# Redirecting superseded per-step state stores to a small rotating set of spare accumulator tiles so that the scalar engine can keep several stores in flight, with the scratch rows rearranged to make room

A Trainium2 kernel in raw Bass, reviewed for correctness before it was run.

## The reference

~~~python
import numpy as np
import jax
import jax.numpy as jnp
def _softmax(x, axis=-1):
    return jax.nn.softmax(x, axis=axis)
def _gelu(x):
    return jax.nn.gelu(x, approximate=True)
def _silu(x):
    return jax.nn.silu(x)
def _sigmoid(x):
    return jax.nn.sigmoid(x)
def _layernorm(x, axis=-1, eps=1e-05):
    m = jnp.mean(x, axis=axis, keepdims=True)
    v = jnp.var(x, axis=axis, keepdims=True)
    return (x - m) / jnp.sqrt(v + eps)
def _scatter_add(tgt, idx, src, axis=0):
    return tgt.at[idx].add(src)
def _segment_sum(src, seg, n):
    return jax.ops.segment_sum(src, seg, n)
kernel_name = 'mk_gnn_resnorm_d2_gnn_r8_7746ac'
def setup_inputs(seed: int=0):
    np.random.seed(seed)
    _w = jnp.asarray
    def _rec_inputs():
        import jax
        import jax.numpy as jnp
        _gk = jax.random.key(seed)
        x = -0.0002117 + 1 * jax.random.normal(jax.random.fold_in(_gk, 1), (12500, 256), jnp.float32)
        src = jax.random.randint(jax.random.fold_in(_gk, 2), (200000,), 0, 12500, jnp.int32)
        dst = jax.random.randint(jax.random.fold_in(_gk, 3), (200000,), 0, 12500, jnp.int32)
        _o = jnp.argsort(dst, stable=True)
        src = src[_o]
        dst = dst[_o]
        return (x, src, dst)
    x, src, dst = _rec_inputs()
    def _L0_gnn_setup():
        import jax, jax.numpy as jnp
        import numpy as np
        N, D_DIM, K, R = (12500, 256, 4, 16)
        E_RAND = 200000
        ETA, LAM, C = (0.5, 0.1, 0.5)
        key = jax.random.key(seed)
        k1, k2, k3, k4 = jax.random.split(key, 4)
        Z = jax.random.normal(k1, (N, D_DIM), jnp.float32)
        U = jax.random.normal(k2, (K, D_DIM, R), jnp.float32) / np.float32(np.sqrt(D_DIM))
        Dmat = jax.random.normal(k3, (D_DIM, D_DIM), jnp.float32) / np.float32(np.sqrt(D_DIM))
        head_w = jnp.ones((K,), jnp.float32) / K
        rnd = jax.random.randint(k4, (2, E_RAND), 0, N)
        loops = jnp.stack([jnp.arange(N), jnp.arange(N)])
        edge_index = jnp.concatenate([rnd, loops], axis=1)
        return {'Z': Z, 'U': U, 'Dmat': Dmat, 'head_w': head_w, 'edge_index': edge_index}
    _L0_gnn_all = _L0_gnn_setup()
    _L0_gnn_in = {k: v for k, v in _L0_gnn_all.items() if k in ('U', 'Dmat', 'head_w')}
    del _L0_gnn_all
    def _L1_gnn_setup():
        import jax, jax.numpy as jnp
        import numpy as np
        N, IN_CH, HEADS, OUT_CH, E = (6250, 256, 4, 64, 100000)
        key = jax.random.key(seed)
        k1, k2, k3, k4, k5 = jax.random.split(key, 5)
        x = jax.random.normal(k1, (N, IN_CH), dtype=jnp.float32)
        edge_index = jax.random.randint(k2, (2, E), 0, N, dtype=jnp.int64)
        bw = float(np.sqrt(6.0 / (IN_CH + HEADS * OUT_CH)))
        ba = float(np.sqrt(6.0 / (HEADS + OUT_CH)))
        weight = jax.random.uniform(k3, (IN_CH, HEADS * OUT_CH), jnp.float32, -bw, bw)
        attn_l = jax.random.uniform(k4, (HEADS, OUT_CH), jnp.float32, -ba, ba)
        attn_r = jax.random.uniform(k5, (HEADS, OUT_CH), jnp.float32, -ba, ba)
        return {'x': x, 'edge_index': edge_index, 'weight': weight, 'attn_l': attn_l, 'attn_r': attn_r}
    _L1_gnn_all = _L1_gnn_setup()
    _L1_gnn_in = {k: v for k, v in _L1_gnn_all.items() if k in ('weight', 'attn_l', 'attn_r')}
    del _L1_gnn_all
    return {'x': x, 'src': src, 'dst': dst, 'L0_gnn_U': _L0_gnn_in['U'], 'L0_gnn_Dmat': _L0_gnn_in['Dmat'], 'L0_gnn_head_w': _L0_gnn_in['head_w'], 'L1_gnn_weight': _L1_gnn_in['weight'], 'L1_gnn_attn_l': _L1_gnn_in['attn_l'], 'L1_gnn_attn_r': _L1_gnn_in['attn_r']}
def reference(x, src, dst, L0_gnn_U, L0_gnn_Dmat, L0_gnn_head_w, L1_gnn_weight, L1_gnn_attn_l, L1_gnn_attn_r):
    import jax
    import jax.numpy as jnp
    def _L0_gnn_ref(Z, U, Dmat, head_w, edge_index):
        import jax, jax.numpy as jnp
        import numpy as np
        N, D_DIM, K, R = (12500, 256, 4, 16)
        E_RAND = 200000
        ETA, LAM, C = (0.5, 0.1, 0.5)
        src, dst = (edge_index[0], edge_index[1])
        scale = np.float32(np.sqrt(R))
        ZU = jnp.einsum('nd,kdr->knr', Z, U)
        zs = ZU[:, src, :]
        zd = ZU[:, dst, :]
        logits = (zs * zd).sum(-1) / scale
        seg_max = jax.vmap(lambda l: jax.ops.segment_max(l, dst, num_segments=N))(logits)
        exp_l = jnp.exp(logits - seg_max[:, dst])
        seg_sum = jax.vmap(lambda e: jax.ops.segment_sum(e, dst, num_segments=N))(exp_l)
        alpha = exp_l / (seg_sum[:, dst] + 1e-16)
        weighted = alpha[..., None] * zs
        agg = jax.vmap(lambda w_: jax.ops.segment_sum(w_, dst, num_segments=N))(weighted)
        w = jax.nn.softmax(head_w)
        ssa = jnp.einsum('k,knr,kdr->nd', w, agg, U)
        Z_half = (1.0 - C) * Z + C * ssa
        DZ = Z_half @ Dmat.T
        residual = Z_half - DZ @ Dmat
        grad_step = Z_half + ETA * (residual @ Dmat)
        return jax.nn.relu(grad_step - ETA * LAM)
    def _L1_gnn_ref(x, edge_index, weight, attn_l, attn_r):
        import jax, jax.numpy as jnp
        import numpy as np
        N, IN_CH, HEADS, OUT_CH, E = (6250, 256, 4, 64, 100000)
        heads, out_ch = attn_l.shape
        n = x.shape[0]
        xt = jnp.matmul(x, weight).reshape(-1, heads, out_ch)
        row, col = (edge_index[0], edge_index[1])
        alpha_l = jnp.einsum('ehd,hd->eh', xt[row], attn_l)
        alpha_r = jnp.einsum('ehd,hd->eh', xt[col], attn_r)
        alpha = jax.nn.softmax(jax.nn.leaky_relu(alpha_l + alpha_r, 0.01), axis=1)
        tmp = jnp.einsum('nh,nhd->nd', alpha[:n], xt[col[:n]])
        out = jnp.broadcast_to(tmp[:, None, :], (n, heads, out_ch))
        return out.reshape(n, heads * out_ch)
    edge_index = jnp.stack([src, dst])
    x = _layernorm(x + _L0_gnn_ref(x, L0_gnn_U, L0_gnn_Dmat, L0_gnn_head_w, edge_index), axis=-1)
    x = _layernorm(x + _L1_gnn_ref(x, edge_index, L1_gnn_weight, L1_gnn_attn_l, L1_gnn_attn_r), axis=-1)
    return x
_drawn_inputs = setup_inputs
def setup_inputs(seed=0):
    import zlib
    import numpy as np
    out = dict(_drawn_inputs(seed))
    spreads = {'L0_gnn_head_w': (0.25, 0.6)}
    factors = {'L0_gnn_U': 2.913}
    for name, (base, spread) in spreads.items():
        noise = np.random.default_rng([zlib.crc32(name.encode()), seed]).standard_normal(out[name].shape)
        drawn = base * np.exp(spread * noise) if base else spread * noise
        out[name] = jnp.asarray(drawn.astype(out[name].dtype))
    for name, factor in factors.items():
        out[name] = (out[name] * factor).astype(out[name].dtype)
    return out
~~~

## The kernel before

This version passed the check below.

Parts that the change does not touch are left out, as marked.

~~~python
from contextlib import ExitStack
import numpy as np
import concourse.bass as bass
from concourse import mybir
from concourse.alu_op_type import AluOpType as ALU
F32 = mybir.dt.float32
I32 = mybir.dt.int32
BF16 = mybir.dt.bfloat16
ACT = mybir.ActivationFunctionType
AX_X = mybir.AxisListType.X
P = 128
N = 12500
E = 200000
D = 256
DC = D // P
K, R = 4, 16
KR = K * R
H, O = 4, 64
HO = H * O
NT = -(-N // P)
ET = -(-E // P)
LASTN = N - (NT - 1) * P
B = 32
S = -(-(ET + NT) // P) * P
SG = S // P
NB = S // B
G = 8
NG = B // G
Q = 4
ZP = 3
AW = KR + K
XW = HO + H
WW = XW + H
NEG = -1e30
PAD = P * (NT + 2)
ETA, LAM, EPS = 0.5, 0.1, 1e-5
T7 = 7
NG7 = NT // T7
DENSE_FIRST = 3
assert NT % (2 * T7) == 0 and S % (2 * B) == 0 and ET + NT <= S and E % P in (0, 64)
def spread(ap, axis, n):
    shape = list(ap.shape)
    shape[axis] = n
    return ap.broadcast_to(shape)
class Count:
# ... lines 46 to 55 left out
def program(nc, x, src, dst, u, dmat, head_w, weight, attn_l, attn_r, out):
    ctx = ExitStack()
    with ctx:
        def sb(name, shape, dt=F32):
            return ctx.enter_context(nc.sbuf_tensor(name, shape, dt))
        def sem(name):
            return ctx.enter_context(nc.semaphore(name))
        dst_rows = nc.dram_tensor("dst_rows", (S, P), I32).ap()
        src_rows = nc.dram_tensor("src_rows", (S, P), I32).ap()
        reset_rows = nc.dram_tensor("reset_rows", (S, P), F32).ap()
        z_table = nc.dram_tensor("z_table", (NT * P, KR), F32).ap()
        xT_store = nc.dram_tensor("xT_store", (NT, P, D), F32).ap()
        xt_table = nc.dram_tensor("xt_table", (NT * P, XW), F32).ap()
        al_table = nc.dram_tensor("al_table", (NT * P, H), F32).ap()
# ... lines 70 to 75 left out
            return a
        z3 = part((NT + 1) * ZP * KR // 2).bitcast(BF16).rearrange("p (t s c) -> p t s c", s=ZP, c=KR)
        zs = part(2 * B * AW).rearrange("p (h j c) -> p h j c", h=2, j=B)
        dslot = part(S)
        keep = part(S // 2).bitcast(BF16)
        shift = part(P)
        corner = part(P)
        oflat = arena[:, at[0]:at[0] + 4 * S]
        onehot = part(B * P).bitcast(BF16).rearrange("p (h j n) -> p h j n", h=2, j=B)
        onehotT = part(B * P // 2).bitcast(BF16).rearrange("p (j e) -> p j e", j=B)
        sums = part(AW * (B + 1)).rearrange("p (c j) -> p c j", c=AW)
        x1 = arena[:, :].rearrange("p (t d) -> p t d", d=D)
        diag = oflat[:, 0:S]
        ulast = oflat[:, S:2 * S]
        keeprow = ulast[0:1, :]
        junk = oflat[:, 2 * S:3 * S]
        dloc = oflat[:, 3 * S:4 * S].rearrange("p (g e) -> p g e", e=P)
        cont = diag.rearrange("p (g e) -> p g e", e=P)
        okrow = ulast.rearrange("p (g e) -> p g e", e=P)
        srcf = junk.rearrange("p (g e) -> p g e", e=P)
        acc = sb("acc", [P, NT + 1, AW])
        zf = acc[:, :, :].rearrange("p t c -> p (t c)")[:, 0:NT * KR].rearrange("p (t c) -> p t c", c=KR)
        xto = sb("xto", [P, 2, T7, WW])
        xto_flat = xto[:, :, :, :].rearrange("p h t c -> p (h t c)")
        dst_sb = xto_flat[:, 0:S].bitcast(I32).rearrange("p (g e) -> p g e", e=P)
        src_sb = xto_flat[:, S:2 * S].bitcast(I32).rearrange("p (g e) -> p g e", e=P)
        zs_flat = zs.rearrange("p h j c -> p (h j c)")
        dst_step = zs_flat[:, 0:S].bitcast(I32).rearrange("p (g e) -> p g e", e=P)
        src_step = zs_flat[:, S:2 * S].bitcast(I32).rearrange("p (g e) -> p g e", e=P)
        wparts = xto_flat[:, 0:B * ZP * AW // 2].bitcast(BF16).rearrange("p (j s c) -> p j s c", s=ZP, c=AW)
        sslot = sb("sslot", [P, S], I32)
        tspace = sb("tspace", [P, S], I32)
        trow = tspace[0:1, :]
        src1 = sb("src1", [P, P], I32)
        dst1 = sb("dst1", [P, P], I32)
        didx = sb("didx", [P, 2, B])
        sidx = sb("sidx", [P, 2, B], I32)
        ident = sb("ident", [P, P])
        ones = sb("ones", [P, P])
        iota_row = sb("iota_row", [P, P])
        iota_i = sb("iota_i", [P, P], I32)
        stepno_i = sb("stepno_i", [P, SG], I32)
        stepno = sb("stepno", [P, SG])
        pno = sb("pno", [P, 3])
        lastt_i = sb("lastt_i", [P, SG], I32)
        lastt = sb("lastt", [P, SG])
        istep = sb("istep", [P, SG])
        istep_i = sb("istep_i", [P, SG], I32)
        tstep = sb("tstep", [P, SG])
        tneg = sb("tneg", [P, SG])
        plast = sb("plast", [P, SG])
        rows = sb("rows", [1, 3, P])
        rmin = sb("rmin", [1, P])
        rnext = sb("rnext", [1, P])
        carry = sb("carry", [1, P + K])
        back = sb("back", [1, P])
        backx = sb("backx", [1, P])
        ratio = sb("ratio", [1, 2, K])
        inmin = sb("inmin", [P, 1])
        ccol = sb("ccol", [P, 1])
        dcol = sb("dcol", [P, 1])
        first_col = sb("first_col", [P, 2])
        fac = sb("fac", [P, K])
        ident_b = sb("ident_b", [P, P], BF16)
        iota_b = sb("iota_b", [P, P], BF16)
        xin = sb("xin", [P, 2, T7, D])
        xTb = sb("xTb", [P, 2, T7, D])
        xin_flat = xin[:, :, :, :].rearrange("p h t d -> p (h t d)")
# ... lines 144 to 160 left out
        wx = sb("wx", [P, DC, WW])
        attn = sb("attn", [1, 2 * HO])
        hw = sb("hw", [1, 3, K])
        hsum = sb("hsum", [1, 3])
        gs = sb("gs", [P, DC, D])
        mz = sb("mz", [P, DC, D])
        w3 = sb("w3", [KR, D])
        wtmp = gs
        rec = sb("rec", [P, 2, T7, K])
        agn = sb("agn", [P, 2, T7, KR])
        lastcol = sb("lastcol", [P, SG + 1])
        aT = [sslot[0:KR, 0:T7 * P].bitcast(F32), tspace[0:KR, 0:T7 * P].bitcast(F32)]
        stats = sb("stats", [P, T7, 6])
        mv = sb("mv", [P, 2, T7, 2])
        rstd = sb("rstd", [P, 2, T7, 3])
        x1T = sb("x1T", [P, 2, D])
        algat = sb("algat", [P, 2, T7, H])
        lg = sb("lg", [P, 2, T7, H])
        lmax = sb("lmax", [P, T7, 2])
        tmp = agn[:, 0, :, :]
        relu_bias = sb("relu_bias", [P, 1])
        psum = [ctx.enter_context(nc.psum_tensor(f"bank{i}", [P, 512], F32)) for i in range(8)]
        sum_ps = psum[0:2]
        tr_ps = [p[:, :].bitcast(BF16) for p in psum[2:4]]
        zd_ps = psum[4:6]
        mid_ps, row_ps = psum[6], psum[7]
        edges_in, u_in, weights_in = sem("edges_in"), sem("u_in"), sem("weights_in")
        rows_out, resets_out = sem("rows_out"), sem("resets_out")
        x_in = [sem(f"x_in{i}") for i in range(2)]
        z_rest = sem("z_rest")
        xT_out = [sem(f"xT_out{i}") for i in range(2)]
# ... lines 192 to 231 left out
        FULL = E // P
        HALF = E - FULL * P
# ... lines 234 to 238 left out
        def _(sp):
# ... lines 240 to 262 left out
            def dense_out(i, h):
                g = 2 * i + h
                sp.wait_ge(zu_copied, g + 1)
                sp.dma_start(rows_of(z_table, g * T7, T7), zf[:, bass.ds(g * T7, T7), :]).then_inc(z_out, 16)
                sp.dma_start(xT_store[bass.ds(g * T7, T7), :, :].rearrange("t p d -> p t d"), xTb[:, h, :, :]).then_inc(xT_out[h], 16)
            with nc.sync.Fori(0, NG7 // 2 - 2) as i:
                for h in range(2):
# ... lines 270 to 290 left out
            def load_xT(g, h):
                sp.dma_start(xTb[:, h, :, :], xT_store[bass.ds(g * T7, T7), :, :].rearrange("t p d -> p t d")).then_inc(xT_in[h], 16)
            def stage_loads(j, h, more_xT, more_x):
                if more_xT:
# ... lines 295 to 300 left out
                if more_x:
                    sp.wait_ge(y_added, (j + 1) * T7)
                    load_x(h, j + 2, x2_in)
            sp.wait_ge(state_stored, S)
            for h in range(2):
                load_xT(h, h)
# ... lines 307 to 318 left out
            with nc.sync.Fori(0, NG7 // 2 - 1) as i:
                for h in range(2):
                    g = 2 * i + h
                    sp.wait_ge(out_ready, g + 1)
                    sp.dma_start(rows_of(out, g * T7, T7), x1[:, bass.ds(g * T7, T7), :]).then_inc(out_sent[h], 16)
            sp.wait_ge(out_ready, NG7 - 1)
            g = NG7 - 2
            sp.dma_start(rows_of(out, g * T7, T7), x1[:, bass.ds(g * T7, T7), :]).then_inc(out_sent[0], 16)
            sp.wait_ge(out_ready, NG7)
            g = NG7 - 1
            sp.dma_start(rows_of(out, g * T7, T7 - 1), x1[:, g * T7:NT - 1, :]).then_inc(out_sent[1], 16)
            sp.dma_start(out[N - LASTN:N, :], x1[0:LASTN, NT - 1, :]).then_inc(out_sent[1], 16)
            sp.wait_ge(out_sent[0], 16 * (NG7 // 2))
            sp.wait_ge(out_sent[1], 16 * (NG7 // 2 + 1))
            sp.wait_ge(z_out, 16 * NG7)
        @block.gpsimd
        def _(pool):
            nc.gpsimd.iota(iota_i[:, :], [[1, P]], base=0, channel_multiplier=0).then_inc(iotas, 1)
            nc.gpsimd.iota(stepno_i[:, :], [[P, SG]], base=0, channel_multiplier=1).then_inc(iotas, 1)
            pool.wait_ge(walk_ready, 1)
            pool.wait_ge(rows_out, 32)
            for table, tile in ((dst_rows, dst_step), (src_rows, src_step)):
                for g in range(SG):
                    pool.indirect_dma_start(tile[:, g, :], None, table,
                                            bass.IndirectOffsetOnAxis(ap=istep_i[:, g:g + 1], axis=0)).then_inc(tiles_gathered, 16)
            pool.wait_ge(z_out, 16 * NG7)
            def gather_block(h, free):
                for g in range(NG):
                    if free is not None:
                        pool.wait_ge(parts_ready, free + g + 1)
                        nc.gpsimd.nop(nofuse=True)
                    for j in range(g * G, (g + 1) * G):
                        pool.indirect_dma_start(zs[:, h, j, 0:KR], None, z_table,
                                                bass.IndirectOffsetOnAxis(ap=sidx[:, h, j:j + 1], axis=0)).then_inc(gathered[h][g], 16)
            for b in range(2):
                pool.wait_ge(idx_ready, b + 1)
# ... lines 355 to 360 left out
            def normalise_sums(g, h):
                nc.gpsimd.tensor_tensor(agn[:, h, :, :].rearrange("p t (k r) -> p t k r", r=R),
                                        acc[:, bass.ds(g * T7, T7), 0:KR].rearrange("p t (k r) -> p t k r", r=R),
                                        spread(rec[:, h, :, :].rearrange("p t (k a) -> p t k a", a=1), 3, R), ALU.mult).then_inc(agn_ready, 1)
            def keep_rows(g, h):
                pool.wait_ge(x1_ready, (g + 1) * T7)
                nc.gpsimd.tensor_copy(x1[:, bass.ds(g * T7, T7), :], xTb[:, h, :, :]).then_inc(x1_kept, 1)
            for g in range(2):
                pool.wait_ge(rec_ready, g + 1)
# ... lines 370 to 381 left out
            for g in range(NG7):
# ... lines 383 to 385 left out
                for t in range(T7):
                    n = g * T7 + t
                    pool.indirect_dma_start(algat[:, h, t, :], None, al_table,
                                            bass.IndirectOffsetOnAxis(ap=src1[:, n:n + 1], axis=0)).then_inc(al_in[h], 16)
                    pool.indirect_dma_start(xto[:, h, t, 0:XW], None, xt_table,
                                            bass.IndirectOffsetOnAxis(ap=dst1[:, n:n + 1], axis=0)).then_inc(xg_in[h], 16)
        @block.vector
        def _(dve):
            vn = Count()
            PERIOD_STEPS = 3 + 10 + 3
            V = nc.vector
# ... lines 397 to 405 left out
            vn.next()
            dve.wait_ge(iotas, 2)
            V.tensor_copy(iota_b[:, :], iota_i[:, :])
            V.tensor_copy(iota_row[:, :], iota_i[:, :]).then_inc(v_step, 1)
# ... lines 410 to 413 left out
            V.tensor_scalar(pno[:, 1:2], stepno[:, 0:1], 1.0, None, ALU.add)
            V.tensor_scalar(pno[:, 2:3], stepno[:, 0:1], float(P - 1), None, ALU.subtract).then_inc(v_step, 1)
            dve.wait_ge(v_step, vn.next())
            V.tensor_scalar(ident[:, :], iota_row[:, :], pno[:, 0:1], None, ALU.is_equal)
# ... lines 418 to 423 left out
            dve.wait_ge(v_step, vn.next())
            V.tensor_tensor(lastt[:, :], lastt_i[:, :], stepno[:, :], ALU.add).then_inc(v_step, 1)
            dve.wait_ge(v_step, vn.next())
            for g in range(SG):
# ... lines 428 to 439 left out
            V.tensor_copy(istep_i[:, :], istep[:, :]).then_inc(walk_ready, 1)
            V.tensor_tensor(tstep[:, :], stepno[:, :], istep[:, :], ALU.subtract).then_inc(v_step, 1)
            dve.wait_ge(v_step, vn.next())
            V.tensor_scalar(tstep[:, :], tstep[:, :], float(NT), None, ALU.min).then_inc(v_step, 1)
            dve.wait_ge(v_step, vn.next())
            V.tensor_scalar(tneg[:, :], tstep[:, :], -float(P), None, ALU.mult).then_inc(v_step, 1)
            dve.wait_ge(v_step, vn.next())
            dve.wait_ge(tiles_gathered, 32 * SG)
# ... lines 448 to 456 left out
            dve.wait_ge(v_step, vn.next())
            V.scalar_tensor_tensor(okrow[:, :, :], dloc[:, :, :], float(P - 1), okrow[:, :, :], ALU.is_le, ALU.mult).then_inc(v_step, 1)
            dve.wait_ge(v_step, vn.next())
            dve.wait_ge(plast_ready, 1)
            V.tensor_copy(plast[:, :], psum[7][:, 0:SG]).then_inc(tab_read, 1)
            dve.wait_ge(tab_read, 1)
            V.tensor_tensor(cont[:, :, 1:P], dloc[:, :, 1:P], dloc[:, :, 0:P - 1], ALU.is_equal)
            V.tensor_tensor(cont[:, :, 0], dloc[:, :, 0], plast[:, :], ALU.is_equal).then_inc(v_step, 1)
            dve.wait_ge(v_step, vn.next())
            V.tensor_tensor(cont[:, :, :], cont[:, :, :], okrow[:, :, :], ALU.mult).then_inc(v_step, 1)
            dve.wait_ge(v_step, vn.next())
            V.tensor_scalar(cont[:, :, :], cont[:, :, :], 1.0, -NEG, ALU.subtract, ALU.mult).then_inc(reset_ready, 1)
            for n, table in enumerate((dslot, sslot, trow)):
                dve.wait_ge(tab_ps, n + 1)
                w = 1 if table is trow else P
                for g in range(0, SG, 4):
                    m = min(4, SG - g) * P
                    last = V.tensor_copy(table[0:w, g * P:g * P + m], psum[4 + g // 4][0:w, 0:m])
                last.then_inc(tab_read, 1)
            dve.wait_ge(tab_read, 4)
            V.memset(keeprow[0:1, 0:1], 0.0)
            V.tensor_tensor(keeprow[0:1, 1:S], trow[0:1, 1:S], trow[0:1, 0:S - 1], ALU.is_equal).then_inc(keeprow_ready, 1)
            for n in range(0, S, 512):
                m = min(512, S - n)
                dve.wait_ge(bcast_ready, 5 + n // 512)
                last = V.tensor_copy(keep[:, n:n + m], psum[4 + n // 512][:, 0:m])
            last.then_inc(tab_read, 1)
            for b in range(2):
                V.tensor_copy(sidx[:, b, :], sslot[:, b * B:(b + 1) * B]).then_inc(idx_ready, 1)
            V.tensor_copy(okrow[:, 0, :], dst_sb[:, 0, :])
            V.tensor_copy(okrow[:, 1, :], src_sb[:, 0, :]).then_inc(tab_read, 1)
            dve.wait_ge(tab_ps, 4)
            V.tensor_copy(dst1[:, :], psum[4][:, 0:P])
            V.tensor_copy(src1[:, :], psum[4][:, P:2 * P]).then_inc(tab_read, 1)
            dve.wait_ge(weights_in, 16 * 5)
            V.tensor_reduce(hsum[0:1, 0:1], hw[0:1, 0, :], AX_X, ALU.max).then_inc(v_step, 1)
            dve.wait_ge(v_step, vn.next())
            V.tensor_scalar(hw[0:1, 1, :], hw[0:1, 0, :], hsum[0:1, 0:1], None, ALU.subtract).then_inc(prep_read, 1)
            dve.wait_ge(prep_exp, 1)
            V.tensor_reduce(hsum[0:1, 1:2], hw[0:1, 2, :], AX_X, ALU.add).then_inc(v_step, 1)
            dve.wait_ge(v_step, vn.next())
            V.reciprocal(hsum[0:1, 2:3], hsum[0:1, 1:2]).then_inc(v_step, 1)
            dve.wait_ge(v_step, vn.next())
            V.tensor_scalar(hw[0:1, 1, :], hw[0:1, 2, :], hsum[0:1, 2:3], None, ALU.mult).then_inc(prep_read, 1)
            dve.wait_ge(prep_ps, 1)
            dve.wait_ge(zu_copied, NG7)
            V.tensor_copy(gs[:, :, :].rearrange("p c d -> p (c d)"), psum[4][:, :]).then_inc(prep_read, 1)
            V.tensor_tensor(ur[:, :, :, :].rearrange("p c k r -> p k c r"), ur[:, :, :, :].rearrange("p c k r -> p k c r"),
                            spread(spread(psum[5][:, 0:K].rearrange("p (k a b) -> p k a b", a=1, b=1), 2, DC), 3, R), ALU.mult).then_inc(prep_read, 1)
            dve.wait_ge(prep_ps, 2)
            V.tensor_tensor(mz[:, :, :].rearrange("p c d -> p (c d)"), dm[:, :, :].rearrange("p c d -> p (c d)"), psum[6][:, :], ALU.subtract).then_inc(v_step, 1)
            dve.wait_ge(v_step, vn.next())
            V.tensor_scalar(mz[:, :, :], mz[:, :, :], 0.5 * ETA, None, ALU.mult).then_inc(v_step, 1)
            dve.wait_ge(v_step, vn.next())
            for c in range(DC):
                blk = mz[:, c, c * P:(c + 1) * P]
                last = V.scalar_tensor_tensor(blk, ident[:, :], 0.5, blk, ALU.mult, ALU.add)
            last.then_inc(prep_read, 1)
            wv = wx[:, :, 0:HO].rearrange("p c (h o) -> p c h o", h=H)
            for n in range(2):
                V.tensor_tensor(wtmp[:, :, :].rearrange("p c (h o) -> p c h o", h=H), wv,
                                spread(psum[7][:, n * HO:(n + 1) * HO].rearrange("p (a h o) -> p a h o", a=1, h=H), 1, DC),
                                ALU.mult).then_inc(v_step, 1)
                dve.wait_ge(v_step, vn.next())
                V.tensor_reduce(wx[:, :, HO + n * H:HO + (n + 1) * H], wtmp[:, :, :].rearrange("p c (h o) -> p c h o", h=H),
                                AX_X, ALU.add).then_inc(v_step, 1)
                dve.wait_ge(v_step, vn.next())
            dve.wait_ge(prep_ps, 3)
            V.tensor_copy(w3[:, :], psum[4][0:KR, 0:D]).then_inc(prep_read, 1)
            dve.wait_ge(tab_read, 7)
            dve.wait_ge(resets_out, 16)
            dve.wait_ge(prep_read, 6)
            V.memset(sums[:, :, 0], 0.0)
            V.memset(keepf[:, :, 0], 0.0).then_inc(v_step, 1)
            dve.wait_ge(v_step, vn.next())
            dve.wait_ge(z_out, 16 * NG7)
            for h in range(2):
                dve.wait_ge(xT_out[h], 16 * (NG7 // 2))
            V.memset(resets[:, :, P:P + 1], 0.0).then_inc(v_step, 1)
            dve.wait_ge(v_step, vn.next())
            for s in range(2):
                for half in range(2):
                    ts = slice(half * NT // 2, (half + 1) * NT // 2)
                    dve.wait_ge(z_parts, 2 * s + half + 1)
                    to = zf[:, ts, :] if s == 0 else z3[:, ts, ZP - 1, :]
                    V.tensor_tensor(to, zf[:, ts, :], z3[:, ts, s, :], ALU.subtract).then_inc(z_rest, 1)
            def copy_indices(b, h):
                V.tensor_copy(didx[:, h, :], dslot[:, bass.ds(b * B, B)]).then_inc(v_step, 1)
                dve.wait_ge(v_step, vn.next())
            def make_onehot(b, h, g, reused):
# ... lines 547 to 551 left out
            def head_products(b, h, g, uses):
                dve.wait_ge(zd_ready, NG * b + g + 1)
                dve.wait_ge(gathered[h][g], 16 * G * uses)
                V.tensor_tensor(prod[:, :, :], zs[:, h, g * G:(g + 1) * G, 0:KR],
                                zd_ps[g % 2][:, :].rearrange("p (j c) -> p j c", j=G), ALU.mult).then_inc(zd_used, 1)
                dve.wait_ge(zd_used, NG * b + g + 1)
                last = V.tensor_reduce(logits[:, h, g * G * K:(g + 1) * G * K], prod[:, :, :].rearrange("p j (k r) -> p (j k) r", r=R),
# ... lines 559 to 564 left out
            def copy_next_indices(b, h):
                V.tensor_copy(sidx[:, h, :], sslot[:, bass.ds(b * B, B)]).then_inc(idx_ready, 1)
            def by_head(row, k):
                return row.rearrange("a (j k) -> a j k", k=K)[:, :, k]
            def scan_steps(b, first, last=False):
# ... lines 570 to 577 left out
                if not first:
                    dve.wait_ge(state_stored, B * b)
                V.tensor_tensor_scan(state.rearrange("p c j -> p (c j)"), keepf.rearrange("p c j -> p (c j)"),
                                     sums.rearrange("p c j -> p (c j)"), 0.0, ALU.mult, ALU.add).then_inc(scan_done, 1)
                if not last:
                    dve.wait_ge(scan_done, b + 1)
                    V.tensor_copy(sums[:, :, 0], state[:, :, B]).then_inc(v_step, 1)
                    dve.wait_ge(v_step, vn.next())
            def period(b, h, uses, reused=True, more_idx=True, more=True):
# ... lines 587 to 598 left out
                dve.wait_ge(lt_ready, b + 1)
                V.tensor_tensor_scan(fwd0, rs[:, 0:P], mid_ps[:, 0:P], NEG, ALU.add, ALU.max).then_inc(ends_ready, 1)
                if more:
                    copy_indices(b + 1, 1 - h)
# ... lines 603 to 607 left out
                V.tensor_tensor(rmin[0:1, :], rows[0:1, 1, :], rows[0:1, 2, :], ALU.min)
                V.tensor_tensor(rnext[0:1, 0:P - K], rows[0:1, 1, 0:P - K], rows[0:1, 2, K:P], ALU.add).then_inc(v_step, 1)
                dve.wait_ge(v_step, vn.next())
                for k in range(K):
# ... lines 612 to 735 left out
            def attend_group(i, h):
# ... lines 737 to 758 left out
                dve.wait_ge(v_step, vn.next())
                V.tensor_reduce(tmp[:, :, :], rowsg.rearrange("p t h o -> p t o h"), AX_X, ALU.add).then_inc(xg_used, 1)
                dve.wait_ge(xg_used, g + 1)
                for t in range(T7):
                    y = x1[:, bass.ds(g * T7 + t, 1), :].rearrange("p a (h o) -> p (a h) o", h=H)
                    V.tensor_tensor(y, y, spread(tmp[:, t:t + 1, :], 1, H), ALU.add).then_inc(v_step, 1)
                    dve.wait_ge(v_step, vn.next())
                    V.nop(nofuse=True)
                    V.bn_stats(stats[:, t, :], x1[:, bass.ds(g * T7 + t, 1), :].rearrange("p a d -> p (a d)")).then_inc(v_step, 1)
                    dve.wait_ge(v_step, vn.next())
                    V.nop(nofuse=True)
# ... lines 770 to 781 left out
        def _(pe):
            T = nc.tensor
# ... lines 784 to 825 left out
            T.matmul(psum[7][:, 0:SG], shift[:, :], lastcol[:, 1:SG + 1], start=True, stop=False)
            T.matmul(psum[7][:, 0:SG], corner[:, :], lastcol[:, 0:SG], start=False, stop=True).then_inc(plast_ready, 1)
            for n, table in enumerate((dloc, srcf)):
                pe.wait_ge(tab_read, n + 1)
                for g in range(SG):
                    last = T.transpose(psum[4 + g // 4][:, (g % 4) * P:(g % 4 + 1) * P], table[:, g, :], ident[:, :])
                last.then_inc(tab_ps, 1)
            pe.wait_ge(tab_read, 3)
            for g in range(SG):
                last = T.matmul(psum[4 + g // 4][0:1, (g % 4) * P:(g % 4 + 1) * P], tstep[:, g:g + 1], ident[:, :], start=True, stop=True)
            last.then_inc(tab_ps, 1)
            pe.wait_ge(keeprow_ready, 1)
            for n in range(0, S, 512):
                m = min(512, S - n)
                T.matmul(psum[4 + n // 512][:, 0:m], ones[0:1, :], keeprow[0:1, n:n + m], start=True, stop=True).then_inc(bcast_ready, 1)
            pe.wait_ge(tab_read, 6)
            T.transpose(psum[4][:, 0:P], okrow[:, 0, :], ident[:, :])
            T.transpose(psum[4][:, P:2 * P], okrow[:, 1, :], ident[:, :]).then_inc(tab_ps, 1)
            pe.wait_ge(weights_in, 16 * 5)
            pe.wait_ge(tab_read, 7)
            T.matmul(psum[7][:, :], ones[0:1, :], attn[0:1, :], start=True, stop=True)
            for a in range(DC):
                for c in range(DC):
                    T.matmul(psum[4][:, a * D:(a + 1) * D], dm[:, c, a * P:(a + 1) * P], dm[:, c, :], start=(c == 0), stop=(c == DC - 1))
            pe.wait_ge(prep_read, 2)
            T.matmul(psum[5][:, 0:K], ones[0:1, :], hw[0:1, 1, :], start=True, stop=True).then_inc(prep_ps, 1)
            pe.wait_ge(prep_read, 3)
            for a in range(DC):
                for c in range(DC):
                    last = T.matmul(psum[6][:, a * D:(a + 1) * D], gs[:, c, a * P:(a + 1) * P], dm[:, c, :], start=(c == 0), stop=(c == DC - 1))
            last.then_inc(prep_ps, 1)
            pe.wait_ge(prep_read, 5)
            for c in range(DC):
                last = T.matmul(psum[4][0:KR, 0:D], ur[:, c, :, :].rearrange("p k r -> p (k r)"), mz[:, c, :], start=(c == 0), stop=(c == DC - 1))
            last.then_inc(prep_ps, 1)
# ... lines 861 to 997 left out
        def _(act):
            A = nc.scalar
            def project(i, first):
                for m in range(2 * T7):
                    h, t, r = m // T7, m % T7, m % 2
                    g = 2 * i + h
                    if t == 0 and not first:
                        act.wait_ge(xT_out[h], 16 * i)
                    act.wait_ge(xt_ps, 2 * T7 * i + m + 1)
                    A.activation(xTb[:, h, t, :], psum[r][:, 0:D], ACT.Copy).then_inc(xt_copied, 1)
                    if t == T7 - 1:
                        act.wait_ge(zu_ps, g + 1)
                        A.activation(zf[:, bass.ds(g * T7, T7), :].rearrange("p t c -> p (t c)"), psum[2 + h][:, 0:T7 * KR],
                                     ACT.Copy).then_inc(zu_copied, 1)
            project(0, True)
            with nc.scalar.Fori(1, NG7 // 2) as i:
                project(i, False)
            act.wait_ge(prep_read, 1)
            A.activation(hw[0:1, 2, :], hw[0:1, 1, :], ACT.Exp).then_inc(prep_exp, 1)
            for s in range(2):
                for half in range(2):
                    ts = slice(half * NT // 2, (half + 1) * NT // 2)
                    if s == 1:
                        act.wait_ge(z_rest, half + 1)
                    else:
                        act.wait_ge(zu_copied, NG7)
                    A.activation(z3[:, ts, s, :], zf[:, ts, :], ACT.Copy).then_inc(z_parts, 1)
            def store_states(b, g):
                _, tiles = nc.values_load_multi_w_load_instructions(
                    trow[0:1, bass.ds(b * B + g * G, G)], engines=[mybir.EngineType.Activation], min_val=0, max_val=NT,
                    skip_runtime_bounds_check_because="the vector engine has clamped the node tile")
                if g == 0:
                    act.wait_ge(scan_done, b + 1)
                for u in range(g * G, (g + 1) * G):
                    if u > 0 or not (type(b) is int and b == 0):
                        act.wait_ge(state_stored, B * b + u)
                    A.activation(acc[:, bass.ds(tiles[u % G], 1), :].rearrange("p a c -> p (a c)"), state[:, :, 1 + u], ACT.Copy
                                 ).then_inc(state_stored, 1)
            def copy_onehots(b, h, g):
                if not (type(b) is int and b == 0):
                    act.wait_ge(zd_ready, NG * (b - 1) + g + 1)
                act.wait_ge(oneT_ps, NG * b + g + 1)
                if g == 0:
                    A.activation(first_col[:, h:h + 1], tr_ps[0][:, 0:1], ACT.Copy)
                A.activation(onehotT[:, g * G:(g + 1) * G, :].rearrange("p j e -> p (j e)"), tr_ps[g % 2][:, :], ACT.Copy).then_inc(oneT_ready, 1)
            def copy_sums(b, first):
                if not first:
                    act.wait_ge(scan_done, b)
                A.activation(keepf[:, :, 1:B + 1], spread(keep[:, bass.ds(b * B, B)].rearrange("p (a j) -> p a j", a=1), 1, AW),
                             ACT.Copy).then_inc(keep_ready, 1)
                for q in range(B // Q):
                    act.wait_ge(sums_ps, (B // Q) * b + q + 1)
                    A.activation(sums[:, :, 1 + q * Q:1 + (q + 1) * Q].rearrange("p c j -> p j c"),
                                 sum_ps[q % 2][:, 0:Q * AW].rearrange("p (j c) -> p j c", c=AW), ACT.Copy).then_inc(sums_copied, 1)
            def period(b, h, more=True):
                first = type(b) is int and b == 0
# ... lines 1054 to 1062 left out
                if more:
                    copy_onehots(b + 1, 1 - h, 2)
                act.wait_ge(x_ready, b + 1)
                A.activation(eexp, xexp, ACT.Exp, scale=float(R) ** -0.5).then_inc(e_ready, 1)
                A.activation(ratio[0:1, 1, :], ratio[0:1, 0, :], ACT.Exp, scale=float(R) ** -0.5).then_inc(ratio_ready, 1)
                if more:
                    copy_onehots(b + 1, 1 - h, 3)
                if not first:
                    act.wait_ge(sums_ps, (B // Q) * b)
                for s, made, rounded in ((0, weighted, hi_ready), (1, rest_ready, mid_ready)):
                    for g in range(NG):
                        js = slice(g * G, (g + 1) * G)
                        act.wait_ge(made, NG * b + g + 1)
                        A.activation(wparts[:, js, s, :], zs[:, h, js, :], ACT.Copy).then_inc(rounded, 1)
                copy_sums(b, first)
                if not first:
                    store_states(b - 1, 0)
                    store_states(b - 1, 1)
            act.wait_ge(tab_read, 7)
            for g in range(NG):
                copy_onehots(0, 0, g)
            period(0, 0)
            period(1, 1)
            with nc.scalar.Fori(1, NB // 2 - 1) as i:
                for h in range(2):
                    period(2 * i + h, h)
            period(NB - 2, 0)
            period(NB - 1, 1, more=False)
            for b, g in ((NB - 2, 2), (NB - 2, 3), (NB - 1, 0), (NB - 1, 1), (NB - 1, 2), (NB - 1, 3)):
                store_states(b, g)
            def root(h, g, variance, ready):
                act.wait_ge(variance, g + 1)
                A.activation(rstd[:, h, :, 0], rstd[:, h, :, 2], ACT.Sqrt).then_inc(ready, 1)
            def normalise(h, g, t, done):
                y = x1[:, bass.ds(g * T7 + t, 1), :].rearrange("p a d -> p (a d)")
                A.activation(y, y, ACT.Identity, bias=rstd[:, h, t, 1:2], scale=rstd[:, h, t, 0:1]).then_inc(done, 1)
            def relu_tile(g, h, t):
                act.wait_ge(y_ps, g * T7 + t + 1)
                A.activation(xTb[:, h, t, :], psum[2 + (h + t) % 2][:, 0:D], ACT.Relu, bias=relu_bias[:, :]).then_inc(relu_done, 1)
            def norm_tile(h, t):
                y = xTb[:, h, t, :]
                A.activation(y, y, ACT.Identity, bias=rstd[:, h, t, 1:2], scale=rstd[:, h, t, 0:1]).then_inc(x1_ready, 1)
            def stage(j, h, dense, tables, reuse):
                if tables:
                    root(1 - h, j - 1, var_ready, rstd_ready)
                    act.wait_ge(nb_ready, j)
                for t in range(DENSE_FIRST):
                    if dense:
# ... lines 1111 to 1114 left out
                if tables:
                    if reuse is not None:
                        act.wait_ge(table_out[1 - h], 32 * reuse)
                    for t in range(T7):
                        act.wait_ge(xt1_ps, (j - 1) * T7 + t + 1)
                        A.activation(xto[:, 1 - h, t, :], psum[6 + (1 - h + t) % 2][:, 0:WW], ACT.Copy).then_inc(xt1_copied, 1)
                if dense:
# ... lines 1122 to 1131 left out
            with nc.scalar.Fori(0, NG7 // 2) as i:
                for h in range(2):
                    g = 2 * i + h
                    act.wait_ge(lg_ready, g + 1)
                    A.activation(lg[:, h, :, :], lg[:, h, :, :], ACT.Exp).then_inc(lg_exp, 1)
                    root(h, g, var2_ready, rstd2_ready)
                    act.wait_ge(nb2_ready, g + 1)
                    for t in range(T7 - 1):
                        y = x1[:, bass.ds(g * T7 + t, 1), :].rearrange("p a d -> p (a d)")
                        A.activation(y, y, ACT.Identity, bias=rstd[:, h, t, 1:2], scale=rstd[:, h, t, 0:1])
                    normalise(h, g, T7 - 1, out_ready)
_INS = ["x", "src", "dst", "L0_gnn_U", "L0_gnn_Dmat", "L0_gnn_head_w", "L1_gnn_weight", "L1_gnn_attn_l", "L1_gnn_attn_r"]
def kernel(**inputs):
# ... lines 1145 to 1148 left out
    for name in _INS:
        a = np.ascontiguousarray(inputs[name])
        arrays[f"in_{name}"] = a
        args.append(nc.dram_tensor(f"in_{name}", a.shape, mybir.dt.from_np(a.dtype), kind="ExternalInput").ap())
    out = nc.dram_tensor("out_0", (N, D), F32, kind="ExternalOutput").ap()
# ... lines 1154 to 1157 left out
~~~

## The change

In the edge walk, the scalar engine stores one state per step into the `acc` tile of that step, and every store waits for the one before it because neighbouring steps often share a tile. Only the last store of a run of equal tiles matters. The change therefore builds a second row of store addresses, `arow`, in which every store that the next step of the same block supersedes goes to one of `NSPARE` spare tiles, in rotation. Within a block, stores then wait only for the store four places back, and `rows` and `rmin` move into `x1T` to pay for the larger `acc`.

~~~diff
--- before.py
+++ after.py
@@ -26,8 +26,9 @@
 NB = S // B
 G = 8
 NG = B // G
 Q = 4
+NSPARE = 4
 ZP = 3
 AW = KR + K
 XW = HO + H
 WW = XW + H
@@ -87,14 +88,16 @@
         x1 = arena[:, :].rearrange("p (t d) -> p t d", d=D)
         diag = oflat[:, 0:S]
         ulast = oflat[:, S:2 * S]
         keeprow = ulast[0:1, :]
+        spare = oflat[0:1, 2 * S:3 * S]
+        arowf = oflat[0:1, 3 * S:4 * S]
         junk = oflat[:, 2 * S:3 * S]
         dloc = oflat[:, 3 * S:4 * S].rearrange("p (g e) -> p g e", e=P)
         cont = diag.rearrange("p (g e) -> p g e", e=P)
         okrow = ulast.rearrange("p (g e) -> p g e", e=P)
         srcf = junk.rearrange("p (g e) -> p g e", e=P)
-        acc = sb("acc", [P, NT + 1, AW])
+        acc = sb("acc", [P, NT + 1 + NSPARE, AW])
         zf = acc[:, :, :].rearrange("p t c -> p (t c)")[:, 0:NT * KR].rearrange("p (t c) -> p t c", c=KR)
         xto = sb("xto", [P, 2, T7, WW])
         xto_flat = xto[:, :, :, :].rearrange("p h t c -> p (h t c)")
         dst_sb = xto_flat[:, 0:S].bitcast(I32).rearrange("p (g e) -> p g e", e=P)
@@ -105,8 +108,9 @@
         wparts = xto_flat[:, 0:B * ZP * AW // 2].bitcast(BF16).rearrange("p (j s c) -> p j s c", s=ZP, c=AW)
         sslot = sb("sslot", [P, S], I32)
         tspace = sb("tspace", [P, S], I32)
         trow = tspace[0:1, :]
+        arow = tspace[32:33, :]
         src1 = sb("src1", [P, P], I32)
         dst1 = sb("dst1", [P, P], I32)
         didx = sb("didx", [P, 2, B])
         sidx = sb("sidx", [P, 2, B], I32)
@@ -123,10 +127,12 @@
         istep_i = sb("istep_i", [P, SG], I32)
         tstep = sb("tstep", [P, SG])
         tneg = sb("tneg", [P, SG])
         plast = sb("plast", [P, SG])
-        rows = sb("rows", [1, 3, P])
-        rmin = sb("rmin", [1, P])
+        x1T = sb("x1T", [P, 2, D])
+        x1T_row = x1T[0:1, :, :].rearrange("a r d -> a (r d)")
+        rows = x1T_row[:, 0:3 * P].rearrange("a (n q) -> a n q", q=P)
+        rmin = x1T_row[:, 3 * P:4 * P]
         rnext = sb("rnext", [1, P])
         carry = sb("carry", [1, P + K])
         back = sb("back", [1, P])
         backx = sb("backx", [1, P])
@@ -172,9 +178,8 @@
         aT = [sslot[0:KR, 0:T7 * P].bitcast(F32), tspace[0:KR, 0:T7 * P].bitcast(F32)]
         stats = sb("stats", [P, T7, 6])
         mv = sb("mv", [P, 2, T7, 2])
         rstd = sb("rstd", [P, 2, T7, 3])
-        x1T = sb("x1T", [P, 2, D])
         algat = sb("algat", [P, 2, T7, H])
         lg = sb("lg", [P, 2, T7, H])
         lmax = sb("lmax", [P, T7, 2])
         tmp = agn[:, 0, :, :]
@@ -334,8 +339,9 @@
         @block.gpsimd
         def _(pool):
             nc.gpsimd.iota(iota_i[:, :], [[1, P]], base=0, channel_multiplier=0).then_inc(iotas, 1)
             nc.gpsimd.iota(stepno_i[:, :], [[P, SG]], base=0, channel_multiplier=1).then_inc(iotas, 1)
+            nc.gpsimd.iota(arow, [[0, S // NSPARE], [1, NSPARE]], base=NT + 1, channel_multiplier=0).then_inc(iotas, 1)
             pool.wait_ge(walk_ready, 1)
             pool.wait_ge(rows_out, 32)
             for table, tile in ((dst_rows, dst_step), (src_rows, src_step)):
                 for g in range(SG):
@@ -480,8 +486,22 @@
                 m = min(512, S - n)
                 dve.wait_ge(bcast_ready, 5 + n // 512)
                 last = V.tensor_copy(keep[:, n:n + m], psum[4 + n // 512][:, 0:m])
             last.then_inc(tab_read, 1)
+            dve.wait_ge(iotas, 3)
+            V.tensor_copy(spare, arow)
+            V.tensor_copy(arowf, trow).then_inc(v_step, 1)
+            stays = keeprow.rearrange("a (b j) -> a b j", j=B)
+            here = arowf.rearrange("a (b j) -> a b j", j=B)[:, :, 0:B - 1]
+            other = spare.rearrange("a (b j) -> a b j", j=B)[:, :, 0:B - 1]
+            dve.wait_ge(v_step, vn.next())
+            V.tensor_tensor(other, other, here, ALU.subtract).then_inc(v_step, 1)
+            dve.wait_ge(v_step, vn.next())
+            V.tensor_tensor(other, other, stays[:, :, 1:B], ALU.mult).then_inc(v_step, 1)
+            dve.wait_ge(v_step, vn.next())
+            V.tensor_tensor(here, here, other, ALU.add).then_inc(v_step, 1)
+            dve.wait_ge(v_step, vn.next())
+            V.tensor_copy(arow, arowf).then_inc(tab_read, 1)
             for b in range(2):
                 V.tensor_copy(sidx[:, b, :], sslot[:, b * B:(b + 1) * B]).then_inc(idx_ready, 1)
             V.tensor_copy(okrow[:, 0, :], dst_sb[:, 0, :])
             V.tensor_copy(okrow[:, 1, :], src_sb[:, 0, :]).then_inc(tab_read, 1)
@@ -522,9 +542,9 @@
                                 AX_X, ALU.add).then_inc(v_step, 1)
                 dve.wait_ge(v_step, vn.next())
             dve.wait_ge(prep_ps, 3)
             V.tensor_copy(w3[:, :], psum[4][0:KR, 0:D]).then_inc(prep_read, 1)
-            dve.wait_ge(tab_read, 7)
+            dve.wait_ge(tab_read, 8)
             dve.wait_ge(resets_out, 16)
             dve.wait_ge(prep_read, 6)
             V.memset(sums[:, :, 0], 0.0)
             V.memset(keepf[:, :, 0], 0.0).then_inc(v_step, 1)
@@ -837,13 +857,13 @@
             pe.wait_ge(keeprow_ready, 1)
             for n in range(0, S, 512):
                 m = min(512, S - n)
                 T.matmul(psum[4 + n // 512][:, 0:m], ones[0:1, :], keeprow[0:1, n:n + m], start=True, stop=True).then_inc(bcast_ready, 1)
-            pe.wait_ge(tab_read, 6)
+            pe.wait_ge(tab_read, 7)
             T.transpose(psum[4][:, 0:P], okrow[:, 0, :], ident[:, :])
             T.transpose(psum[4][:, P:2 * P], okrow[:, 1, :], ident[:, :]).then_inc(tab_ps, 1)
             pe.wait_ge(weights_in, 16 * 5)
-            pe.wait_ge(tab_read, 7)
+            pe.wait_ge(tab_read, 8)
             T.matmul(psum[7][:, :], ones[0:1, :], attn[0:1, :], start=True, stop=True)
             for a in range(DC):
                 for c in range(DC):
                     T.matmul(psum[4][:, a * D:(a + 1) * D], dm[:, c, a * P:(a + 1) * P], dm[:, c, :], start=(c == 0), stop=(c == DC - 1))
@@ -1023,15 +1043,17 @@
                         act.wait_ge(zu_copied, NG7)
                     A.activation(z3[:, ts, s, :], zf[:, ts, :], ACT.Copy).then_inc(z_parts, 1)
             def store_states(b, g):
                 _, tiles = nc.values_load_multi_w_load_instructions(
-                    trow[0:1, bass.ds(b * B + g * G, G)], engines=[mybir.EngineType.Activation], min_val=0, max_val=NT,
+                    arow[0:1, bass.ds(b * B + g * G, G)], engines=[mybir.EngineType.Activation], min_val=0, max_val=NT + NSPARE,
                     skip_runtime_bounds_check_because="the vector engine has clamped the node tile")
                 if g == 0:
                     act.wait_ge(scan_done, b + 1)
+                    if not (type(b) is int and b == 0):
+                        act.wait_ge(state_stored, B * b)
                 for u in range(g * G, (g + 1) * G):
-                    if u > 0 or not (type(b) is int and b == 0):
-                        act.wait_ge(state_stored, B * b + u)
+                    if u >= NSPARE:
+                        act.wait_ge(state_stored, B * b + u - NSPARE + 1)
                     A.activation(acc[:, bass.ds(tiles[u % G], 1), :].rearrange("p a c -> p (a c)"), state[:, :, 1 + u], ACT.Copy
                                  ).then_inc(state_stored, 1)
             def copy_onehots(b, h, g):
                 if not (type(b) is int and b == 0):
@@ -1077,9 +1099,9 @@
                 copy_sums(b, first)
                 if not first:
                     store_states(b - 1, 0)
                     store_states(b - 1, 1)
-            act.wait_ge(tab_read, 7)
+            act.wait_ge(tab_read, 8)
             for g in range(NG):
                 copy_onehots(0, 0, g)
             period(0, 0)
             period(1, 1)
~~~

## The check

The check is the build for the chip, then a run in the instruction-level simulator with its race detector on. The run must end, and the outputs must be finite and agree with the reference within bounds. The ways it can end:

A. it passes
B. a data race: two accesses to the same memory (SBUF, PSUM or DRAM) that nothing orders, a PSUM bank conflict among them
C. a semaphore race: a wait that different increments can meet, or an increment or clear that is not ordered with a wait and can change what the wait sees
D. deadlock or hang: instructions wait on each other for ever, whether the build finds the cycle, the simulator stops, or the run times out
E. NaN or inf turns up in an output or on the way
F. wrong values: finite, but they differ from the reference by more than the check allows
G. a read of memory that was never written or still holds another tile's data, or an access out of bounds
H. the build refuses the kernel: no space, an operand or instruction that the hardware rules do not allow, or a check of the builder such as low-precision accumulation
I. the chip stops the program with an error

## The review, before the run

Constants: NT = 98, S = 1664, B = 32, NB = 52, NSPARE = 4.

**WAW between stores in `acc` (highest risk).**
- `arow` starts as 99 + t % 4. The three vector ops compute `here + (spare - here) * stays`, with `stays[:, :, 1:B]` against `here` 0..B-2. Step t is thus diverted when `trow[t+1] == trow[t]` in the same block. The last step of a block keeps its real tile.
- `tstep` is step number minus consumed edge tiles, clamped to NT, and should rise by 0 or 1 per step. Equal tiles are then contiguous, and a real tile is written at most once per block.
- For `u >= NSPARE` the wait is B*b + u - 3, so store u-4, the previous owner of the spare slot, has finished. Any four neighbouring steps use distinct slots.
- At `g == 0` the wait for B*b drains the previous block. This covers u = 0..3 and a run that continues into the next block. Block 0 has no predecessor.
- The last store of each run still reaches its real tile.

**Bounds.** `acc` has 103 tiles, the largest index is 102, and `max_val=NT + NSPARE` is 102. The spares begin at float 99*68 = 6732, past the end of `zf` at 6272.

**`state_stored`.** There is still one increment per step, 1664 in all, so SP's wait for S and the scan's wait for B*b hold. Several increments may now be in flight, all from in-order ACT. `hi_ready` already runs ahead of its waits the same way.

**`tab_read`.** The increments are plast 1, tables 2–4, keep 5, `arow` 6, `okrow` 7, `dst1`/`src1` 8. PE's waits become 7 and 8, ACT's 8 and DVE's 8. Waits 1–4 precede the new increment. A wait on 6 or 7 in lines not shown would be off by one, but every visible one was moved.

**`iotas`.** Pool issues the third iota before `pool.wait_ge(walk_ready, 1)`, so there is no cycle. DVE's early wait for 2 still covers the first two in-order iotas.

**`spare` and `arowf`** reuse partition 0 of `junk`/`srcf` and `dloc`. PE's transposes of both ended at `tab_ps` 1 and 2, which DVE has waited for. The next owners are `onehot`, `onehotT` and `sums`. DVE and ACT reach them after `tab_read` 8.

**`keeprow`.** It is read after the `bcast_ready` waits, so its write is complete. `V.tensor_copy(okrow[:, 0, :], ...)` overwrites it only after the multiply's `v_step` wait. The unsignalled `spare` copy precedes the signalled `arowf` copy on one queue, an existing pattern here.

**`arow` on partition 32 of `tspace`.** ACT's register loads follow `act.wait_ge(tab_read, 8)`. `aT[1]` also covers partition 32, but is written only in the dense stage after all states are stored, as with `trow`. The copies between partitions 32 and 0 have one input each. The hang rule on the Trainium skill's VectorE page needs two SBUF inputs in different quadrants. Every two-input op here stays on partition 0.

**`rows` and `rmin` in `x1T`.** 3*128 + 128 = 512 floats, exactly one row of `[2, D]`. The scan phase uses them. `x1T` is needed only for normalised rows, which depend on the last stored states. No visible line touches it earlier.

**Space.** `acc` grows 1088 bytes per partition; `rows` and `rmin` free 2048.

**Numerics.** Integers up to 102 are exact in fp32 and survive the cast to int32.

**Build.** The iota pattern is [[0, 416], [1, 4]], 1664 elements onto a flat [1, 1664] output. The counts agree, but a shape check could object. A register load from partition 32 is also new.

Least trust: the `arow` row itself, meaning the flat iota output, the partition-32 register load and the one-step shift of `stays`. The shift works out by index; the other two look legal.

A 82%, B 6%, C 2%, D 2%, E 1%, F 3%, G 1%, H 3%, I 0%
Forecast: A.

## The result

The version failed with a data race.

~~~text
RaceCondition: Serialization hazard (Pool instruction with Q7 core 2 writing SBUF partitions 32-47 then Pool instruction with Q7 core 0 writing SBUF partitions 32-47): the earlier instruction is Pool instruction #7 and engine Pool is only synchronized with Pool instructions through #4 when the current instruction issues; two Q7 cores both reading, or both writing, the same 16 SBUF partitions at the same time can corrupt data and hang the Pool engine (seen on trn2 hardware). Make the Pool engine wait for the earlier instruction's completion before it issues the current one.
Earlier instruction:
I-380 :  PL Iota out=[dt.int32@stepno_i_set:[[13, 128], [1, 13]]] pattern=[[128, 13]] base=0 channel_multiplier=1  update:S[iotas]++1
Current instruction:
I-381 :  PL Iota out=[dt.int32@tspace_set+53248:[[1664, 1], [1, 1664]]] pattern=[[0, 416], [1, 4]] base=99 channel_multiplier=0  update:S[iotas]++1
~~~

## The repair

A later version passed the same check. Against the failing version:

~~~diff
--- before.py
+++ after.py
@@ -334,18 +334,19 @@
             sp.dma_start(rows_of(out, g * T7, T7 - 1), x1[:, g * T7:NT - 1, :]).then_inc(out_sent[1], 16)
             sp.dma_start(out[N - LASTN:N, :], x1[0:LASTN, NT - 1, :]).then_inc(out_sent[1], 16)
             sp.wait_ge(out_sent[0], 16 * (NG7 // 2))
             sp.wait_ge(out_sent[1], 16 * (NG7 // 2 + 1))
             sp.wait_ge(z_out, 16 * NG7)
         @block.gpsimd
         def _(pool):
             nc.gpsimd.iota(iota_i[:, :], [[1, P]], base=0, channel_multiplier=0).then_inc(iotas, 1)
             nc.gpsimd.iota(stepno_i[:, :], [[P, SG]], base=0, channel_multiplier=1).then_inc(iotas, 1)
+            pool.wait_ge(iotas, 2)
             nc.gpsimd.iota(arow, [[0, S // NSPARE], [1, NSPARE]], base=NT + 1, channel_multiplier=0).then_inc(iotas, 1)
             pool.wait_ge(walk_ready, 1)
             pool.wait_ge(rows_out, 32)
             for table, tile in ((dst_rows, dst_step), (src_rows, src_step)):
                 for g in range(SG):
                     pool.indirect_dma_start(tile[:, g, :], None, table,
                                             bass.IndirectOffsetOnAxis(ap=istep_i[:, g:g + 1], axis=0)).then_inc(tiles_gathered, 16)
             pool.wait_ge(z_out, 16 * NG7)
             def gather_block(h, free):
~~~

## Why

**The fault.** The change adds a third iota on Pool, directly behind two others and with no wait in front of it:

`nc.gpsimd.iota(stepno_i[:, :], [[P, SG]], base=0, channel_multiplier=1).then_inc(iotas, 1)`
`nc.gpsimd.iota(arow, [[0, S // NSPARE], [1, NSPARE]], base=NT + 1, channel_multiplier=0).then_inc(iotas, 1)`

`stepno_i` has 128 partitions. `arow = tspace[32:33, :]` is one partition starting at 32. The message shows the same shapes: `[[13, 128], [1, 13]]` with SG = 13, then `[[1664, 1], [1, 1664]]` at `tspace_set+53248`, which is 32 * 1664.

**Order of events.** Pool runs on eight Q7 cores. The Trainium skill's "GPSIMD Engine Reference" says consecutive Pool instructions are no barrier between cores, and that each core starts the next instruction once its own share is done.

In the `stepno_i` iota, core 2 writes partitions 32-47. In the `arow` iota, the tool says core 0 writes partitions 32-47. Core 0 can finish partitions 0-15 of `stepno_i` and go on to partition 32 of `tspace` while core 2 is still writing `stepno_i`. Two cores can then write in the same 16-partition group at once.

The bytes are disjoint, since `stepno_i` and `tspace` are separate tensors. The hazard is over the 16-partition group, and comparing buffers does not show it.

The first two iotas make no such pair. Both start at partition 0 and span 128 partitions, so the same core serves 32-47 in each. Every later Pool instruction follows `pool.wait_ge(walk_ready, 1)`. The vector engine raises `walk_ready` only after `dve.wait_ge(iotas, 2)`. The new iota is the only one added to the unguarded window.

**The repair.** It is one line before the third iota: `pool.wait_ge(iotas, 2)`. Until the third iota issues, only the first two can raise `iotas`, so a value of 2 means both have completed on all cores. The message asks for exactly this wait. It is a real ordering and a cure. It cannot deadlock, because both increments come from instructions earlier on the same queue.

The wait also makes `dve.wait_ge(iotas, 2)` independent of completion order among the three iotas. No run shows that this was a fault.

Everything else in the change is the same in the version that passed. That covers the diverted stores in `arow`, the relaxed `state_stored` waits, the renumbered `tab_read` waits, `spare` and `arowf`, `rows` and `rmin` inside `x1T`, the register load from partition 32, and the iota's shape. None of it had to change to cure this failure, though the placement of `arow` at partition 32 is one half of the hazard.

**Not settled.** The message names core 0 for an instruction starting at partition 32. This fits cores being counted from the instruction's start partition, but one message does not prove that rule. Its number #7 is the `stepno_i` iota, which it prints as the earlier instruction, but which line #4 is cannot be told from what is shown. Two other cures look likely: keeping `arow` on partition 0 of a buffer, or issuing its iota after `pool.wait_ge(walk_ready, 1)`. Both are not run.

## On a chip

It can fail there: the tool message says two Q7 cores writing the same 16 partitions at once can corrupt data and hang the Pool engine, and that this was seen on trn2 hardware. The GPSIMD page of the Trainium skill supports the overlap, since cores do not wait for one another between instructions. How often this pair would overlap on a chip is not shown.

## The review in hindsight

The step that went wrong is "Pool issues the third iota before `pool.wait_ge(walk_ready, 1)`, so there is no cycle. DVE's early wait for 2 still covers the first two in-order iotas." The absence of a cycle is right, but the step tested the new instruction for deadlock and for semaphore counts only. It took in-order issue on Pool as order among its eight cores, without checking.

The code showed the warning sign: a 128-partition iota, then an iota on `tspace[32:33, :]`, with no `pool.wait_ge` between them. The earlier pair differed, because both of its iotas start at partition 0 and cover all partitions.

The review did look at partition 32, but only for ACT's register loads, the overlap with `aT[1]`, the vector copies and the quadrant rule of the vector engine. It did not ask what partition 32 means for the Pool instruction that writes the row. It named "the flat iota output" among the places of least trust, but for its shape, which passed.

That core 0 serves partition 32 here was hard to predict. The stated mapping of core k to partitions 16k to 16k+15 would give core 2 for both writes. The missing wait behind a changed start partition was still visible.

The arithmetic on the spares, the `tab_read` counts, the bounds and the `x1T` overlay stands, since the repaired version passes with all of it unchanged.

## What to carry to other kernels

When a change adds a GpSimd instruction, compare its start partition and partition count with those of every Pool instruction that may still be running. If a 16-partition group could be written by different cores in the two, or read by different cores in both, put a wait on the earlier one's completion between them, even when the tensors are disjoint. Program order on Pool is not order among its eight cores. A scratch row placed at partition 32 instead of 0 is enough to raise the question.
